# A change to a kernel

A Trainium2 kernel in raw Bass. Each change is traced through the code before it is run; then its result is given, and at the end why.

## The inputs

From the reference program:

~~~python
kernel_name = 'mk_gnn_preln_d4_gnn_r16_9c8155'
~~~

The reference program's inputs, by name, type and shape:

~~~text
x: float32 [3125, 64]
src: int32 [100000]
dst: int32 [100000]
edge_attr_64: float32 [100000, 64]
L0_gnn_W: float32 [8, 64, 64]
L0_gnn_a: float32 [8, 128, 1]
L0_gnn_merge_kernel: float32 [512, 64]
L1_gnn_w1_l: float32 [64, 64]
L1_gnn_b1: float32 [64]
L1_gnn_w1_r: float32 [64, 64]
L1_gnn_w2_l: float32 [64, 64]
L1_gnn_b2: float32 [64]
L1_gnn_w2_r: float32 [64, 64]
L2_gnn_W: float32 [64, 128]
L2_gnn_b: float32 [64]
L3_gnn_W_att: float32 [64, 512]
L3_gnn_att_src: float32 [8, 64]
L3_gnn_att_dst: float32 [8, 64]
L3_gnn_bias_att: float32 [64]
L3_gnn_W1: float32 [64, 128]
L3_gnn_b1: float32 [128]
L3_gnn_W2: float32 [128, 64]
L3_gnn_b2: float32 [64]
L3_gnn_ln1_g: float32 [64]
L3_gnn_ln1_b: float32 [64]
L3_gnn_ln2_g: float32 [64]
L3_gnn_ln2_b: float32 [64]
~~~

## The kernel

This version passes the check below. Parts that the changes do not touch are left out, as marked.

~~~python
import math
from contextlib import ExitStack
import concourse.bass as bass
from concourse import mybir
from concourse.bass import OrderedEngineSet
F32 = mybir.dt.float32
BF16 = mybir.dt.bfloat16
F16 = mybir.dt.float16
I32 = mybir.dt.int32
ALU = mybir.AluOpType
ACT = mybir.ActivationFunctionType
AX = mybir.AxisListType
N, E, F, H = 3125, 100000, 64, 8
P = 125
W = N // P
T = 4
U = 8
G = E // (P * T)
LANES = 128
HF = H * F
D = 25
V = N // D
KV = G + V - 1
UV = 12
CW = 26 * D
C = -(-E // LANES)
# ... lines 27 to 33 stand in the diff
WIDE = 112
BATCH = 16
DEEP = 6
TRAIL = DEEP - 1
TILE = 128
TILES = (E + TILE - 1) // TILE
LAST = E - (TILES - 1) * TILE
TB = (TILES + TILE - 1) // TILE
RING = 12
PACK = 16
FIELD = 8
BLK = 128
J = 16
NW = W * BLK // J
# ... lines 48 to 58 stand in the diff
NP = -(-TILES // PART)
RING3 = 320
R3 = F + 1 + H
E_PAD = TILES * TILE
STEPS2 = TILES + W - 1
KT = -(-STEPS2 // PACK) * PACK
class Own:
    def __init__(self, eng, sem):
        self.eng, self.sem, self.n = eng, sem, 0
# ... lines 68 to 72 left out
    last = steps // u - 1
# ... lines 74 to 82 left out
    with nc.Fori(1, last, 1, engines=OrderedEngineSet([eng.engine]), hint_back_edge=True) as q:
# ... lines 84 to 87 left out
def over(ap, shape):
    return ap.to_broadcast(list(shape))
class SharedSems:
    def __init__(self, nc, stack, n):
        self.nc, self.used = nc, 0
        self.all = [stack.enter_context(nc.semaphore(f"shared{i}")) for i in range(n)]
        assert [x.num for x in self.all] == list(range(self.all[0].num, self.all[0].num + n))
    def reset(self):
        if self.used:
            first = self.all[0].num
            self.nc.all_engine_barrier(sems_to_clear=range(first, first + self.used))
        self.used = 0
# ... lines 100 to 102 left out
class Scope:
    def __init__(self, nc, stack, tag, shared=None):
        self.nc, self.stack, self.tag, self.shared = nc, stack, tag, shared
        if shared:
            shared.reset()
    def sb(self, name, shape, dt=F32):
        return self.stack.enter_context(self.nc.sbuf_tensor(f"{self.tag}_{name}", shape, dt))
    def ps(self, name, shape=(128, 512)):
        return self.stack.enter_context(self.nc.psum_tensor(f"{self.tag}_{name}", list(shape), F32))
    def sem(self, name):
        return self.shared.take()
    def sems(self, name, n):
        return [self.sem(f"{name}{i}") for i in range(n)]
# ... lines 116 to 122 left out
        last = v.memset(weights[:, i:i + 1], float(2 ** (FIELD + i - 1) if i else 1))
# ... lines 124 to 127 left out
class Unpack:
    def __init__(self, nc, engine, kind, words, count):
        self.nc, self.engine, self.kind, self.words, self.count, self.last = nc, engine, kind, words, count, -1
    def window(self, k):
        assert k == self.last + 1
        self.last = k
# ... lines 134 to 150 left out
        return self.engine.snap(place).with_bounds(min_val=0, max_val=ring - 1)
# ... lines 152 to 155 left out
def layer_norm(nc, own, s, x, y, relu=True):
# ... lines 157 to 183 left out
        blank = s.sem("blank")
        block = stack.enter_context(nc.Block())
# ... lines 186 to 219 left out
        def _(dve):
            dve.wait_ge(iota_made, 1)
            nc.vector.tensor_copy(m.node_iota[:, :], ints[:, :])
            nc.vector.tensor_copy(m.step_iota[:, :], step_ints[:, 0:KV])
            nc.vector.tensor_copy(m.tile_iota[:, :], step_ints[:, :])
            nc.vector.tensor_copy(m.node_row[:, :], step_ints[:, 0:P])
            nc.vector.tensor_copy(m.window_iota[:, :], step_ints[:, 0:J])
            nc.vector.tensor_copy(m.code_iota[:, :].rearrange("p (b d) -> p b d", d=D),
                                  step_ints[0:P, 0:CW].rearrange("p (d b) -> p b d", d=D))
            nc.vector.tensor_copy(m.group_iota[:, :], group_ints[:, :])
# ... lines 230 to 238 left out
        whole = s.sb("whole", [LANES, C], I32)
# ... lines 240 to 242 left out
        own_sem, to_pe, from_pe = s.sem("dve_step"), s.sem("operands_ready"), s.sem("sums_ready")
        ps = s.ps("sums")
        block = stack.enter_context(nc.Block())
# ... lines 246 to 285 left out
        def _(pe):
            pe.wait_ge(to_pe, 1)
            nc.tensor.matmul(ps[:, 0:KV], m.ones[0:100, :], done[:, 0, :], start=True, stop=False)
            nc.tensor.matmul(ps[:, 0:KV], m.ones[0:100, :], done[:, 1, :], start=False, stop=True).then_inc(from_pe, 1)
        @block.sync
        def _(sp):
            sp.wait_ge(coded, 1)
            sp.dma_start(m.codes[:, :].rearrange("(p c) a -> p c a", p=LANES), code[:, :, :]).then_inc(codes_written, 16)
            sp.wait_ge(codes_written, 16)
# ... lines 295 to 298 left out
        count = Count(nc, s, m)
        block = stack.enter_context(nc.Block())
        tables.write(block, count)
class Count:
    def __init__(self, nc, s, m):
        self.nc, self.m = nc, m
        used = DEEP * CW + 3 * N
# ... lines 306 to 312 left out
        self.ps = [s.ps(f"count_ps{i}", (128, 2, 512)) for i in range(2)]
        self.codes_in, self.sum_out = s.sems("codes_in", DEEP), s.sems("sum_out", DEEP)
        self.hot_ready = s.sem("hot_ready")
        self.count_ready, self.sum_ready, self.go = s.sem("count_ready"), s.sem("sum_ready"), s.sem("count_go")
# ... lines 317 to 349 left out
    def values(self, table, k, n, count=UV):
        _, values = self.nc.values_load_multi_w_load_instructions(
            table[0:1, bass.ds(k, count)], engines=[mybir.EngineType.SP], min_val=0, max_val=n - 1,
            skip_runtime_bounds_check_because="order_edges counts groups and windows within their bounds")
# ... lines 354 to 381 left out
    def act(self, act):
        nc, m = self.nc, self.m
        def step(q, j):
# ... lines 385 to 393 left out
            nc.scalar.activation(self.src_hot[b][:, :, :], self.off[b][:, :, :], ACT.Relu, scale=-1.0,
                                 bias=m.ones[0:P, 0:1]).then_inc(self.src_hot_ready, 1)
# ... lines 396 to 411 left out
class Tables:
    def __init__(self, nc, s, m):
        self.nc, self.s, self.m = nc, s, m
        norm_scratch(s)
        used = DEEP * CW
        self.vec, self.h_turned = s.sb("vec", [F, 2 * H]), m.arena[0:F, used:used + N]
        self.score_rows = m.arena[0:H, used + N:used + 3 * N].rearrange("h (a n) -> h a n", a=2)
        self.ps_t = [s.ps(f"turned{i}") for i in range(2)]
        self.ps_v, self.ps_s = s.ps("vec_ps"), s.ps("score_ps")
        self.own_sem = s.sem("dve_step")
        self.h_ready, self.turned, self.copied = s.sem("h_ready"), s.sem("turned"), s.sem("copied")
# ... lines 423 to 426 left out
    def write(self, block, count):
        nc, m, s = self.nc, self.m, self.s
        @block.vector
        def _(dve):
            own = Own(dve, self.own_sem)
            v = nc.vector
            layer_norm(nc, own, s, m.x[:, :, :], m.h[:, :, :])
            v.memset(s.mean[:, 0:1], 0.0).then_inc(self.h_ready, 1)
            dve.wait_ge(self.vec_ready, 1)
            v.tensor_copy(self.vec[:, :], self.ps_v[0:F, 0:2 * H]).then_inc(self.vec_copied, 1)
            dve.wait_ge(self.scores_ready, 1)
            far = self.ps_s[0:P, 0:W * H].rearrange("p (w h) -> p w h", h=H)
            own(v.tensor_scalar(m.far_past[:, :, :], far, -0.8, None, ALU.mult))
            own(v.tensor_scalar(m.far_left[:, :, :], far, -1.0, 2.0, ALU.mult, ALU.add))
            count.dve(dve)
        @block.tensor
        def _(pe):
# ... lines 444 to 450 left out
            for c in range(self.chunks):
                if c >= 2:
                    pe.wait_ge(self.copied, c - 1)
# ... lines 454 to 456 left out
                last.then_inc(self.turned, 1)
            pe.wait_ge(self.vec_copied, 1)
            pe.wait_ge(self.copied, self.chunks)
# ... lines 460 to 471 left out
        def _(act):
            norm_root(nc, act, s, 1)
            for c in range(self.chunks):
                act.wait_ge(self.turned, c + 1)
                n = P * (min(4 * c + 4, W) - 4 * c)
                nc.scalar.activation(self.h_turned[:, 4 * c * P:4 * c * P + n], self.ps_t[c % 2][0:F, 0:n],
                                     ACT.Copy).then_inc(self.copied, 1)
            for c in range(self.chunks):
                act.wait_ge(self.rows_ready, c + 1)
                n = P * (min(4 * c + 4, W) - 4 * c)
                for a, scale in enumerate((1.0, 0.2)):
                    nc.scalar.activation(self.score_rows[:, a, 4 * c * P:4 * c * P + n], self.ps_t[c % 2][0:H, 0:n],
                                         ACT.Copy, scale=scale).then_inc(self.rows_copied, 1)
            count.act(act)
        @block.sync
        def _(sp):
            sp.wait_ge(self.rows_copied, 2 * self.chunks)
            sp.dma_start(m.score_rows.rearrange("a h n -> h a n"), self.score_rows).then_inc(self.written, 16)
# ... lines 490 to 642 stand in the diff
        self.chunks = [(w, min(AT_ONCE, W - w)) for w in range(0, W, AT_ONCE)]
        n = len(self.chunks)
        self.order = [*range(n), *range(n - HELD, n), *range(n - HELD)]
        self.first, self.per = [0, n], n
        self.loads = [x for x in range(2 * n) if not n <= x < n + HELD]
        self.buffer = {}
        for i, x in enumerate(self.loads):
# ... lines 650 to 652 left out
        arena = m.arena[0:P, :].rearrange("p (i v c) -> p i v c", i=HELD, c=CW)
        self.sb = [arena[:, i, :, :] for i in range(HELD)]
# ... lines 655 to 660 left out
        for lo, hi in ((0, WIDE), (WIDE, P)):
# ... lines 662 to 664 left out
def count_sum(nc, m, tag, turn_no, with_tiles=False):
# ... lines 666 to 668 left out
    with ExitStack() as stack:
        s = Scope(nc, stack, tag, m.shared)
        h_one = s.sb("h_one", [P, W, F + 1])
        sums = [s.sb(f"sums{i}", [F + 1, AT_ONCE * P]) for i in range(2)]
        ps = [s.ps(f"ps{i}") for i in range(2)]
        turned_ps = [s.ps(f"turned_ps{i}") for i in range(2)]
        h_ready, sums_ready, sums_copied, turned, done = (
            s.sem(n) for n in ("h_ready", "sums_ready", "sums_copied", "turned", "done"))
        tiles = Tiles(nc, s, m) if with_tiles else None
        block = stack.enter_context(nc.Block())
        if tiles:
            @block.gpsimd
            def _(pool):
                tiles.gpsimd(pool)
        @block.sync
        def _(sp):
            for c, x in enumerate(order):
                if c == HELD and tiles:
                    tiles.sp(sp)
                if c >= HELD:
                    sp.wait_ge(sums_ready, c - HELD + 1)
                if x in held.loads and x >= EARLY:
                    held.load(sp, x)
# ... lines 692 to 706 left out
        def _(act):
            for c, (w, n) in enumerate(chunks):
                act.wait_ge(sums_ready, c + 1)
                if c >= 2:
                    act.wait_ge(turned, c - 1)
                nc.scalar.activation(sums[c % 2][:, 0:n * P], ps[c % 2][0:F + 1, 0:n * P], ACT.Copy).then_inc(sums_copied, 1)
        @block.tensor
        def _(pe):
            def turn(c):
                w, n = chunks[c]
                pe.wait_ge(sums_copied, c + 1)
                if c >= 2:
                    pe.wait_ge(done, c - 1)
                for i in range(n):
                    last = nc.tensor.transpose(turned_ps[c % 2][0:P, i * (F + 1):(i + 1) * (F + 1)],
                                               sums[c % 2][:, i * P:(i + 1) * P], m.ident[0:F + 1, 0:F + 1])
                last.then_inc(turned, 1)
            pe.wait_ge(h_ready, 1)
            for c, x in enumerate(order):
                w, n = chunks[c]
                counts = held.sb[held.buffer[x]]
# ... lines 728 to 747 left out
        self.bounds, self.last = s.sb("bounds", [TILE, W - 1]), s.sb("last_of_tile", [TILE, TB])
# ... lines 749 to 755 left out
        self.ps = s.ps("tiles_ps", (128, 2, 512))
# ... lines 757 to 767 left out
        whole = self.used(TB - 1) - 1
# ... lines 769 to 778 left out
        own = Own(dve, self.step)
        self.own = own
# ... lines 781 to 808 left out
        v, m, own = self.nc.vector, self.m, self.own
# ... lines 810 to 836 left out
def tile_sum(nc, m, tag, edge_attr):
    rounds_n, batches = -(-STEPS2 // U), (TILES + U - 1) // U
    with ExitStack() as stack:
        s = Scope(nc, stack, tag, m.shared)
        rows = s.sb("rows", [TILE, RING, U, F])
        attr = s.sb("attr", [TILE, RING, U, F])
        hot = [s.sb(f"hot{i}", [TILE, U, P]) for i in range(4)]
        sum_ps = [s.ps(f"sum_ps{i}") for i in range(4)]
        hot_ready, msg_ready, sums_ready, acc_ready, zeroed = (
# ... lines 846 to 849 left out
        block = stack.enter_context(nc.Block())
# ... lines 851 to 857 left out
        def _(sp):
            for b in range(batches):
# ... lines 860 to 866 left out
                whole = n if b + 1 < batches else n - 1
                first = b * U * TILE
# ... lines 869 to 873 left out
        def _(pool):
            nc.gpsimd.memset(m.acc[:, :, 0:F], 0.0).then_inc(zeroed, 1)
            windows3.gpsimd(pool)
            for b in range(batches):
                if b >= RING:
                    pool.wait_ge(sums_ready, finished(b))
                for t in range(tiles_of(b)):
                    k = U * b + t
                    pool.indirect_dma_start(rows[:, b % RING, t, :], None, m.hidden_rows[:, :],
                                            bass.IndirectOffsetOnAxis(ap=m.tile_src[:, k:k + 1], axis=0)
                                            ).then_inc(rows_in[b % RING], 16)
        @block.vector
        def _(dve):
# ... lines 887 to 897 left out
            def accumulate(r):
                dve.wait_ge(sums_ready, r + 1)
                for k in steps_of(r):
# ... lines 901 to 903 left out
                    here, j = m.acc[:, bass.ds(window, 1), 0:F], k - U * r
                    v.tensor_tensor(here, here, sum_ps[r % 4][0:P, j * F:(j + 1) * F].unsqueeze(1),
                                    ALU.add).then_inc(acc_ready, 1)
# ... lines 907 to 922 left out
        def _(pe):
            unpack = Unpack(nc, nc.tensor, mybir.EngineType.PE, m.tile_words, W)
            for r in range(rounds_n):
# ... lines 926 to 932 left out
                if r >= 4:
                    pe.wait_ge(acc_ready, U * (r - 3))
                flat = rows[:, :, :, :].rearrange("p b t f -> p (b t) f")
                for k in steps_of(r):
                    j, place = k - U * r, unpack.place(k, unpack.window(k), U * RING)
                    last = nc.tensor.matmul(sum_ps[r % 4][0:P, j * F:(j + 1) * F], hot[r % 4][:, j, :],
                                            flat[:, bass.ds(place, 1), :].rearrange("p a f -> p (a f)"),
                                            start=True, stop=True)
# ... lines 941 to 988 stand in the diff
        self.turned_sb = s.sb(f"{tag}_sb", [128, W * P])
        self.ready, self.turned = s.sem(f"{tag}_in_ready"), s.sem(f"{tag}_turned")
        self.copied, self.out_ready = s.sem(f"{tag}_copied"), s.sem(f"{tag}_out")
        self.chunks = (W + 3) // 4
    def pe_turn(self, pe, cat, width):
        pe.wait_ge(self.ready, 1)
        for c in range(self.chunks):
            if c >= 2:
                pe.wait_ge(self.copied, c - 1)
# ... lines 998 to 1000 left out
            last.then_inc(self.turned, 1)
    def pe_out(self, pe, width, weight):
        pe.wait_ge(self.copied, self.chunks)
# ... lines 1004 to 1006 left out
        last.then_inc(self.out_ready, 1)
    def act(self, act, width):
        for c in range(self.chunks):
            act.wait_ge(self.turned, c + 1)
            n = P * (min(4 * c + 4, W) - 4 * c)
            self.nc.scalar.activation(self.turned_sb[0:width, 4 * c * P:4 * c * P + n], self.ps_t[c % 2][0:width, 0:n],
                                      ACT.Copy).then_inc(self.copied, 1)
    def banks(self):
        for b in range(4):
            n = min(8, W - 8 * b)
            yield 8 * b, n, self.ps_o[b][0:P, 0:n * F].rearrange("p (w f) -> p w f", f=F)
def finish_layer0(nc, m):
# ... lines 1019 to 1061 stand in the diff
            for x in range(EARLY):
                m.held.load(sp, x)
def finish_mean(nc, m, tag, weight, bias, kind):
    with ExitStack() as stack:
        s = Scope(nc, stack, tag, m.shared)
        norm_scratch(s)
        cat = s.sb("cat", [P, W, 2 * F])
        inv = s.sb("inv", [P, W])
        ps_t = [s.ps(f"ps_t{i}") for i in range(2)]
        ps_o = [s.ps(f"ps_o{i}") for i in range(4)]
        dense = Dense(nc, s, m, ps_t, ps_o, "dense")
        own_sem, rows_ready, written = s.sem("dve_step"), s.sem("rows_ready"), s.sem("written")
        block = stack.enter_context(nc.Block())
        @block.vector
        def _(dve):
            own, v = Own(dve, own_sem), nc.vector
# ... lines 1078 to 1083 left out
            dve.wait_ge(dense.out_ready, 1)
# ... lines 1085 to 1095 left out
            v.memset(inv[:, :], 0.0).then_inc(rows_ready, 1)
        @block.tensor
        def _(pe):
            dense.pe_turn(pe, cat, 2 * F)
            dense.pe_out(pe, 2 * F, weight)
        @block.scalar
        def _(act):
            dense.act(act, 2 * F)
            if kind == "last":
                norm_root(nc, act, s, 1)
        if kind == "last":
            @block.sync
            def _(sp):
                sp.wait_ge(rows_ready, 1)
                sp.dma_start(m.hidden_rows[:, :].rearrange("(w p) c -> p w c", p=P), m.h[:, :, :]).then_inc(written, 16)
                sp.wait_ge(written, 16)
# ... lines 1112 to 1119 left out
class Windows3:
    def __init__(self, nc, s, m):
        self.nc, self.m = nc, m
        self.dst_i, self.key = s.sb("w3_dst", [TILE, TB, TILE], I32), s.sb("w3_key", [TILE, TB, TILE])
        self.block, self.rest = s.sb("w3_block", [TILE, TB, TILE]), s.sb("w3_rest", [TILE, TB, TILE])
# ... lines 1125 to 1127 left out
        self.bounds, self.last = s.sb("w3_bounds", [TILE, NW - 1]), s.sb("w3_last", [TILE, TB])
# ... lines 1129 to 1139 left out
        self.blank, self.low, self.zero = s.sb("w3_blank", [TILE, 46, 2 * H]), s.sb("w3_low", [1, H]), s.sb("w3_zero", [BLK - P, R3])
        self.ps, self.small = s.ps("w3_ps", (128, 2, 512)), s.ps("w3_small")
# ... lines 1142 to 1144 left out
    def used(self, b):
# ... lines 1146 to 1153 left out
    def load(self, sp):
        m = self.m
        full = TILE * TILE * (TB - 1)
        whole = self.used(TB - 1) - 1
# ... lines 1158 to 1185 left out
        own = Own(dve, self.step)
        self.own = own
# ... lines 1188 to 1227 left out
        v, m, own = self.nc.vector, self.m, self.own
# ... lines 1229 to 1245 left out
        before, inside = self.small[0:P, 64:64 + W], self.small[0:P, 128:128 + W]
# ... lines 1247 to 1284 left out
        rows = s.sb("rows", [P, W, R3])
        loop = s.sb("loop", [BLK, W, H])
        ps_t = [s.ps(f"turned{i}") for i in range(2)]
        ps_v, ps_s = s.ps("vec_ps"), s.ps("score_ps")
        own_sem, h_ready, turned, copied = s.sem("dve_step"), s.sem("h_ready"), s.sem("turned"), s.sem("copied")
        vec_ready, vec_copied, scores_ready = s.sem("vec_ready"), s.sem("vec_copied"), s.sem("scores_ready")
        rows_ready, values_ready, written = s.sem("rows_ready"), s.sem("values_ready"), s.sem("written")
        block = stack.enter_context(nc.Block())
# ... lines 1293 to 1333 left out
        def _(act):
            norm_root(nc, act, s, 1)
            for c in range(chunks):
                act.wait_ge(turned, c + 1)
                n = P * (min(4 * c + 4, W) - 4 * c)
                nc.scalar.activation(h_turned[:, 4 * c * P:4 * c * P + n], ps_t[c % 2][0:F, 0:n], ACT.Copy).then_inc(copied, 1)
        @block.sync
        def _(sp):
            sp.dma_start(m.x_rows.rearrange("(w p) f -> p w f", p=P), m.x[:, :, :]).then_inc(written, 16)
            sp.wait_ge(rows_ready, 1)
            sp.dma_start(m.table3[0:N, :].rearrange("(w p) c -> p w c", p=P), rows[:, :, :]).then_inc(written, 16)
            sp.wait_ge(values_ready, 1)
            sp.dma_start(m.node_values[:, :].rearrange("(w p) c -> p w c", p=P), m.values3[:, :, :]).then_inc(written, 16)
            sp.dma_start(m.node_loop[:, :].rearrange("(w p) h -> p w h", p=BLK), loop[:, :, :]).then_inc(written, 16)
            sp.wait_ge(written, 64)
# ... lines 1349 to 1354 left out
        rows = s.sb("rows", [TILE, RING3, R3])
# ... lines 1356 to 1359 left out
        key, same, gate = s.sb("key", [PART, TILE]), s.sb("same", [PART, TILE + 1]), s.sb("gate", [PART, TILE + 1])
        in_first, in_last = s.sb("in_first", [PART, TILE]), s.sb("in_last", [PART, TILE])
        raw = s.sb("raw", [PART, TILE, 2 * H])
        z, top, spare = s.sb("z", [PART, H, TILE]), s.sb("top", [PART, H, TILE]), s.sb("spare", [TILE, H * TILE])
        near = spare[0:PART, :].rearrange("p (h e) -> p h e", h=H)
# ... lines 1365 to 1377 left out
        sum_ps = [s.ps(f"sum_ps{i}") for i in range(4)]
        own_sem = s.sem("dve_step")
        (scattered, firsts_in, found_in) = s.pool_dma_sems("pool", 3)
        keys_in, keys_blank, raw_in, loops_in = s.sems("keys_in", 3), s.sem("keys_blank"), s.sem("raw_in"), s.sem("loops_in")
# ... lines 1382 to 1385 left out
        hot_ready, sums_ready, acc_ready = (s.sem(n) for n in ("hot_ready", "sums_ready", "acc_ready"))
        less_ready, loop_exp, loop_turned, select_ready = (s.sem(n) for n in ("less_ready", "loop_exp", "loop_turned", "select_ready"))
        rows_in, base = m.rows_in, list(m.rows_base)
        block = stack.enter_context(nc.Block())
# ... lines 1390 to 1601 left out
            def sums(g):
                pe.wait_ge(hot_ready, g + 1)
                if g >= 4:
                    pe.wait_ge(acc_ready, STEPS * (g - 3))
                for k in steps_of(g):
                    i, place = k - STEPS * g, unpack.place(k, unpack.window(k), RING3)
                    last = nc.tensor.matmul(sum_ps[g % 4][:, i * (F + 1):(i + 1) * (F + 1)],
                                            hot[g % 3][:, i, :, :].rearrange("p h j -> p (h j)"),
                                            rows[:, bass.ds(place, 1), 0:F + 1].rearrange("p a f -> p (a f)"),
                                            start=True, stop=True)
                last.then_inc(sums_ready, 1)
# ... lines 1613 to 1644 left out
def finish_layer3(nc, m, io, out):
    with ExitStack() as stack:
# ... lines 1647 to 1649 left out
        turned_sb = [s.sb(f"turned_sb{i}", [F, H, BLK]) for i in range(2)]
        share = [s.sb(f"share{i}", [TILE, BLK // J, F]) for i in range(2)]
        inv = s.sb("inv", [TILE, NW])
# ... lines 1653 to 1656 left out
        value, vectors = s.sb("value", [F, H, F]), s.sb("vectors", [P, 6 * F])
        ff1, ff1_b, ff2 = s.sb("ff1", [F, 2 * F]), s.sb("ff1_b", [2 * F, 1]), s.sb("ff2", [2 * F, F])
        loaded = s.sem("loaded")
        ps_t, ps_r = [s.ps(f"heads_t{i}") for i in range(2)], [s.ps(f"own_ps{i}") for i in range(2)]
        ps_o = [s.ps(f"heads_o{i}") for i in range(4)]
        dense1 = Dense(nc, s, m, ps_t, ps_o, "ffn")
        own_sem, own_in, acc_ready, turned = s.sem("dve_step"), s.sem("own_in"), s.sem("acc_ready"), s.sem("heads_turned")
        copied, heads_out, share_used = s.sem("heads_copied"), s.sem("heads_out"), s.sem("share_used")
# ... lines 1665 to 1667 left out
        block = stack.enter_context(nc.Block())
# ... lines 1669 to 1718 left out
            def turn(w):
                pe.wait_ge(acc_ready, w + 1)
                for a in range(2):
                    if w:
                        pe.wait_ge(copied, 2 * w + a - 1)
                    for i in range(per // 2):
                        last = nc.tensor.transpose(ps_t[a][0:F, i * TILE:(i + 1) * TILE],
                                                   m.acc[:, w * per + a * per // 2 + i, 0:F], m.ident[:, :])
                    last.then_inc(turned, 1)
# ... lines 1728 to 1755 left out
        def _(act):
# ... lines 1757 to 1767 left out
            for c in range(chunks):
                act.wait_ge(ff_psum, c + 1)
                n = P * (min(4 * c + 4, W) - 4 * c)
                nc.scalar.activation(hidden[:, 4 * c * P:4 * c * P + n], ps_t[c % 2][:, 0:n], ACT.Relu,
                                     bias=ff1_b[:, 0:1]).then_inc(ff_ready, 1)
# ... lines 1773 to 1790 left out
def program(nc, io, out):
    m = Memory()
    with ExitStack() as stack:
        def sb(name, shape, dt=F32):
            return stack.enter_context(nc.sbuf_tensor(name, shape, dt))
        def ints(name, shape):
            return sb(name, shape, I32)
        m.ident, m.ones, m.upto = (sb(n, [128, 128]) for n in ("ident", "ones", "upto"))
# ... lines 1799 to 1811 left out
        m.counts = dram("counts", (V + DEEP, P, CW))
        m.score_rows, m.table3 = dram("score_rows", (2, H, N)), dram("table3", (N + BLK - P, R3))
# ... lines 1814 to 1817 left out
        m.shared = SharedSems(nc, stack, 48)
        with ExitStack() as first:
            def first_sb(name, shape, dt=F32):
                return first.enter_context(nc.sbuf_tensor(name, shape, dt))
# ... lines 1822 to 1824 left out
            m.rows = first_sb("rows", [P, 3 * F])
            m.tile_iota, m.node_row, m.step_iota = (first_sb(n, [TILE, k]) for n, k in (
                ("tile_iota", KT), ("node_row", P), ("step_iota", KV)))
            m.sums = first_sb("sums", [P, W, F + 1])
            m.tile_rel = first.enter_context(nc.sbuf_tensor("tile_rel", [TILE, KT], F32))
            m.tile_words = first.enter_context(nc.sbuf_tensor("tile_words", [1, KT // PACK], I32))
            with ExitStack() as held:
                m.arena = held.enter_context(nc.sbuf_tensor("arena", [128, HELD * AT_ONCE * V // W * CW], F32))
                m.held = Counts(nc, held, m)
                with ExitStack() as layer0:
                    def layer0_sb(name, shape, dt=F32):
                        return layer0.enter_context(nc.sbuf_tensor(name, shape, dt))
                    m.wt0, m.at0, m.merge = layer0_sb("wt0", [F, HF]), layer0_sb("at0", [F, 2 * H]), layer0_sb("merge", [F, H, F])
                    m.last_key = layer0_sb("last_key", [100, 2], I32)
                    m.node_iota = layer0_sb("node_iota", [P, P])
                    m.group_iota = layer0_sb("group_iota", [100, 2])
                    m.far_past, m.far_left = layer0_sb("far_past", [P, W, H]), layer0_sb("far_left", [P, W, H])
                    with ExitStack() as early:
                        def early_sb(name, shape, dt=F32):
                            return early.enter_context(nc.sbuf_tensor(name, shape, dt))
                        m.src_run, m.dst_run = early_sb("src_run", [LANES, C], I32), early_sb("dst_run", [LANES, C], I32)
                        m.code_iota = early_sb("code_iota", [P, CW], F16)
                        m.fine = Memory()
                        m.fine.group_f, m.fine.window_f, m.fine.first, m.fine.same = (
                            early_sb(f"fine_{n}", [128, KV]) for n in ("group_f", "window_f", "first", "same"))
                        m.fine.group, m.fine.place = early_sb("fine_group", [1, KV], I32), early_sb("fine_place", [1, KV + TRAIL], I32)
# ... lines 1851 to 1857 stand in the diff
                count_sum(nc, m, "l1a", 0, with_tiles=True)
                finish_mean(nc, m, "l1a_end", m.sage1[:, :], m.rows[:, 0:F], "hidden")
                count_sum(nc, m, "l1b", 1)
                finish_mean(nc, m, "l1b_end", m.sage2[:, :], m.rows[:, F:2 * F], "last")
            tile_sum(nc, m, "l2", io["edge_attr"])
            finish_mean(nc, m, "l2_end", m.edge_w[:, :], m.rows[:, 2 * F:3 * F], "edges")
            tables3(nc, m)
        m.acc = stack.enter_context(nc.sbuf_tensor("acc3", [TILE, NW, F + 1], F32))
        attend3(nc, m)
        finish_layer3(nc, m, io, out)
def kernel(**inputs):
# ... lines 1869 to 1872 left out
    a0, w0 = a["L0_gnn_a"], a["L0_gnn_W"]
# ... lines 1874 to 1899 left out
~~~

## The check

Each version is built for the chip and then run in the instruction-level simulator with its race detector on. The run must end, and the outputs must be finite and agree with the reference within bounds. A version can fail by a data race, a semaphore race, a deadlock, NaN or inf, wrong values, a read of memory that it has not written, or a refusal by the build. The simulator fills memory that was never written with NaN and refuses most reads of bytes that still belong to an earlier tile. The race detector takes semaphore waits and drains, with what follows from them, as order. Queue order serves between TensorE's matmuls and transposes, except in the row-tile case below; on another engine it does not order a compute instruction's write after an earlier compute instruction's read, whatever the distance. It also counts as data races, when nothing orders them, two engines on one PSUM bank and 32-partition quadrant, reads included; two matmuls from different row tiles of one tiling mode into one bank and quadrant; and two Pool instructions in which different Q7 cores both read or both write the same 16 partitions, the cores being counted from each operand's start partition. A wait on an engine's compute instruction covers its earlier compute instructions. Most reads of SBUF or PSUM bytes last written under another tensor's name are refused, padding included.

## Change 1, to the kernel above

~~~diff
--- before.py
+++ after.py
@@ -27,7 +27,6 @@
 REST = E - (LANES - 1) * C
 PADS = LANES * C - E
 FAR = 1.0e30
-BLOCK = 5
 AT_ONCE = 2
 HELD = 4
 EARLY = 2
@@ -48,11 +47,11 @@
 STEPS3 = TILES + NW - 1
 KJ = -(-STEPS3 // PACK) * PACK
 STEPS = 4
-BLOCKS = [(0, 4), (4, 4), (8, 4), (12, 4), (16, 3), (19, 3), (22, 3)]
-WIDEST = 4
-IN_BANK = 7
-BANKS = -(-WIDEST * H // IN_BANK)
-ZS = 4
+BLOCKS = [(0, 7), (7, 6), (13, 6), (19, 6)]
+WIDEST = 7
+PAIR = 2
+IN_BANK = 4
+ZS = 6
 RAWS = 4
 LOWEST = math.exp(-4.0)
 PART = 64
@@ -490,153 +489,218 @@
             count.sp(sp)
             sp.wait_ge(self.written, 16)
 def attend(nc, m, tag):
-    steps = [(b, w) for b in range(len(BLOCKS)) for w in range(W)]
+    blocks = [(p, w0, n) for p in range(0, H, PAIR) for w0, n in BLOCKS]
+    steps = [(b, w) for b in range(len(blocks)) for w in range(W)]
     with ExitStack() as stack:
         s = Scope(nc, stack, tag, m.shared)
-        size = H * WIDEST * P
-        near, near_less = (m.arena[0:P, i * size:(i + 1) * size] for i in range(2))
-        z = [m.arena[0:P, 2 * size:3 * size], *(s.sb(f"z{i}", [P, size]) for i in range(1, ZS))]
-        raw = [s.sb(f"raw{i}", [P, P // D, WIDEST * D]) for i in range(RAWS)]
-        laid = [m.arena[0:P, 3 * size + i * WIDEST * P:3 * size + (i + 1) * WIDEST * P] for i in range(2)]
+        size, used = WIDEST * P, 0
+        z, near, raw, laid = [], [], [], []
+        for group, n, columns in ((z, ZS, PAIR * size), (near, 2, 2 * PAIR * size), (raw, RAWS, size), (laid, 2, size)):
+            for i in range(n):
+                group.append(m.arena[0:P, used:used + columns])
+                used += columns
+        sums = [m.arena[0:F + 1, used:used + PAIR * size], s.sb("sums", [F + 1, PAIR * size])]
+        used += PAIR * size
+        share = m.arena[0:P, used:used + PAIR * WIDEST * F].rearrange("p (h w f) -> p h w f", h=PAIR, f=F)
+        value = s.sb("value", [F + 1, H, F + 1])
+        inv = s.sb("inv", [P, PAIR, WIDEST])
         h_one = m.sums
-        count_ps = [s.ps(f"count_ps{i}") for i in range(2)]
-        sum_ps = [s.ps(f"sum_ps{i}") for i in range(BANKS)]
-        near_in, raw_in = s.sem("near_in"), s.sems("raw_in", RAWS)
+        count_ps, sum_ps = s.ps("count_ps", (128, 2, 512)), s.ps("sum_ps", (128, 4, 512))
+        head_ps = s.ps("head_ps", (128, PAIR, 512))
+        near_in, raw_in = s.sems("near_in", 2), s.sems("raw_in", RAWS)
         h_ready, laid_out, added, bent, raised = (s.sem(n) for n in ("h_ready", "laid_out", "added", "bent", "raised"))
         count_ready, weighed, summed, evicted = (s.sem(n) for n in ("count_ready", "weighed", "summed", "evicted"))
+        blank, value_ready, value_copied = s.sem("blank"), s.sem("value_ready"), s.sem("value_copied")
+        heads_ready, inv_ready, shared, gathered, kept = (
+            s.sem(n) for n in ("heads_ready", "inv_ready", "shared", "gathered", "kept"))
         block = stack.enter_context(nc.Block())
-        half = H // 2
-        def width(k):
-            return BLOCKS[steps[k][0]][1] * P
-        def scores(k, a=None):
-            heads = z[k % ZS][:, 0:H * width(k)].rearrange("p (h n) -> p h n", h=H)
-            return heads if a is None else heads[:, a * half:(a + 1) * half, :]
-        def units(n, bank):
-            return [i * H + h for h in range(H) for i in range(n) if (i * H + h) // IN_BANK == bank]
-        def opening(n, bank):
-            return units(n, bank)[0]
-        def closing(n, bank):
-            return units(n, bank)[-1]
+        def count(k):
+            return blocks[steps[k][0]][2]
+        def scores(k):
+            return z[k % ZS][:, 0:PAIR * count(k) * P].rearrange("p (h n) -> p h n", h=PAIR)
+        def near_rows(b):
+            return near[b % 2][:, 0:2 * PAIR * blocks[b][2] * P].rearrange("p (a h n) -> p a h n", a=2, h=PAIR)
         @block.sync
         def _(sp):
             def load_near(b):
-                w0, n = BLOCKS[b]
-                if b:
-                    sp.wait_ge(added, W * b)
-                for a, rows in enumerate((near, near_less)):
-                    sp.dma_start(rows[:, 0:H * n * P].rearrange("p (h n) -> p h n", h=H),
-                                 m.score_rows[a, :, w0 * P:(w0 + n) * P].partition_broadcast(P)).then_inc(near_in, 16)
+                p, w0, n = blocks[b]
+                if b >= 2:
+                    sp.wait_ge(added, W * (b - 1))
+                for a in range(2):
+                    sp.dma_start(near_rows(b)[:, a, :, :],
+                                 m.score_rows[a, p:p + PAIR, w0 * P:(w0 + n) * P].partition_broadcast(P)).then_inc(near_in[b % 2], 16)
             def load_raw(k):
                 b, w = steps[k]
-                w0, n = BLOCKS[b]
+                p, w0, n = blocks[b]
                 if k >= RAWS:
                     sp.wait_ge(laid_out, k - RAWS + 1)
+                to = raw[k % RAWS][:, 0:n * P].rearrange("p (v c) -> p v c", c=n * D)
                 for lo, hi in ((0, WIDE), (WIDE, P)):
-                    sp.dma_start(raw[k % RAWS][lo:hi, :, 0:n * D],
+                    sp.dma_start(to[lo:hi, :, :],
                                  m.counts[w * (P // D):(w + 1) * (P // D), lo:hi, w0 * D:(w0 + n) * D].rearrange("v i c -> i v c")
                                  ).then_inc(raw_in[k % RAWS], 16)
             load_near(0)
             for k, (b, w) in enumerate(steps):
                 load_raw(k)
-                if w == 0 and b:
-                    load_near(b)
+                if w == RAWS and b + 1 < len(blocks):
+                    load_near(b + 1)
         @block.gpsimd
         def _(pool):
+            g = nc.gpsimd
+            g.memset(value[:, :, :], 0.0).then_inc(blank, 1)
+            pool.wait_ge(blank, 1)
+            g.memset(value[F:F + 1, :, F:F + 1], 1.0).then_inc(blank, 1)
+            pool.wait_ge(blank, 2)
+            def gather(b):
+                p, w0, n = blocks[b]
+                here = m.gathered[:, w0:w0 + n, :]
+                pool.wait_ge(shared, b + 1)
+                if p == 0:
+                    g.tensor_tensor(here, share[:, 0, 0:n, :], share[:, 1, 0:n, :], ALU.add).then_inc(gathered, 1)
+                    return
+                g.tensor_tensor(here, here, share[:, 0, 0:n, :], ALU.add).then_inc(kept, 1)
+                pool.wait_ge(kept, b - len(BLOCKS) + 1)
+                g.tensor_tensor(here, here, share[:, 1, 0:n, :], ALU.add).then_inc(gathered, 1)
             for k, (b, w) in enumerate(steps):
                 pool.wait_ge(raw_in[k % RAWS], 32 * (k // RAWS + 1))
                 if k >= 2:
                     pool.wait_ge(count_ready, k - 1)
-                n = BLOCKS[b][1]
-                nc.gpsimd.tensor_copy(laid[k % 2][:, 0:n * P].rearrange("p (b v d) -> p b v d", b=n, d=D),
-                                      raw[k % RAWS][:, :, 0:n * D].rearrange("p v (b d) -> p b v d", d=D)).then_inc(laid_out, 1)
+                n = count(k)
+                g.tensor_copy(laid[k % 2][:, 0:n * P].rearrange("p (b v d) -> p b v d", b=n, d=D),
+                              raw[k % RAWS][:, 0:n * P].rearrange("p (v b d) -> p b v d", b=n, d=D)).then_inc(laid_out, 1)
+                if b and w == 5:
+                    gather(b - 1)
+            gather(len(blocks) - 1)
         @block.vector
         def _(dve):
             v = nc.vector
             def add(k):
                 b, w = steps[k]
                 if w == 0:
-                    dve.wait_ge(near_in, 32 * (b + 1))
+                    dve.wait_ge(near_in[b % 2], 32 * (b // 2 + 1))
                 if k >= ZS:
-                    dve.wait_ge(summed, 2 * (k - ZS + 1))
-                n = width(k)
-                for h in range(H):
-                    last = v.scalar_tensor_tensor(z[k % ZS][:, h * n:(h + 1) * n], near_less[:, h * n:(h + 1) * n],
-                                                  m.far_past[:, w, h:h + 1], near[:, h * n:(h + 1) * n], ALU.add, ALU.max)
+                    dve.wait_ge(summed, k - ZS + 1)
+                rows = near_rows(b)
+                for i in range(PAIR):
+                    h = blocks[b][0] + i
+                    last = v.scalar_tensor_tensor(scores(k)[:, i, :], rows[:, 1, i, :], m.far_past[:, w, h:h + 1], rows[:, 0, i, :],
+                                                  ALU.add, ALU.max)
                 last.then_inc(added, 1)
-            def weigh(k, a):
-                if a == 0:
-                    dve.wait_ge(count_ready, k + 1)
-                dve.wait_ge(raised, 2 * k + a + 1)
-                counts = over(count_ps[k % 2][0:P, 0:width(k)].unsqueeze(1), (P, half, width(k)))
-                v.scalar_tensor_tensor(scores(k, a), scores(k, a), LOWEST, counts, ALU.max, ALU.mult).then_inc(weighed, 1)
-            def evict(b):
-                w0, n = BLOCKS[b]
-                dve.wait_ge(summed, 2 * W * (b + 1))
-                for i in range(-(-n * H // IN_BANK)):
-                    first, units = w0 * H + IN_BANK * i, min(IN_BANK, n * H - IN_BANK * i)
-                    got = sum_ps[i][0:P, 0:units * (F + 1)].rearrange("p (u f) -> p u f", f=F + 1)
-                    v.tensor_copy(m.acc[:, first * F:(first + units) * F].rearrange("p (u f) -> p u f", f=F), got[:, :, 0:F])
-                    last = v.tensor_copy(m.acc[:, W * HF + first:W * HF + first + units], got[:, :, F])
-                last.then_inc(evicted, 1)
+            def weigh(k):
+                dve.wait_ge(raised, k + 1)
+                dve.wait_ge(count_ready, k + 1)
+                n = count(k)
+                for c in range(2):
+                    lo, hi = IN_BANK * c * P, min(IN_BANK * (c + 1), n) * P
+                    here = scores(k)[:, :, lo:hi]
+                    last = v.scalar_tensor_tensor(here, here, LOWEST, over(count_ps[0:P, c, 0:hi - lo].unsqueeze(1), (P, PAIR, hi - lo)),
+                                                  ALU.max, ALU.mult)
+                last.then_inc(weighed, 1)
+            def divide(b):
+                n = blocks[b][2]
+                got = head_ps[0:P, :, 0:n * (F + 1)].rearrange("p h (w f) -> p h w f", f=F + 1)
+                dve.wait_ge(heads_ready, b + 1)
+                v.tensor_scalar(inv[:, :, 0:n], got[:, :, :, F], 1e-30, None, ALU.max).then_inc(inv_ready, 1)
+                dve.wait_ge(inv_ready, 2 * b + 1)
+                v.reciprocal(inv[:, :, 0:n], inv[:, :, 0:n]).then_inc(inv_ready, 1)
+                dve.wait_ge(inv_ready, 2 * b + 2)
+                if b:
+                    dve.wait_ge(gathered, b)
+                v.tensor_tensor(share[:, :, 0:n, :], got[:, :, :, 0:F], over(inv[:, :, 0:n].unsqueeze(3), (P, PAIR, n, F)),
+                                ALU.mult).then_inc(shared, 1)
             v.memset(h_one[:, :, F:F + 1], 1.0)
             v.tensor_copy(h_one[:, :, 0:F], m.h[:, :, :]).then_inc(h_ready, 1)
-            add(0)
-            add(1)
+            for k in range(3):
+                add(k)
             for k, (b, w) in enumerate(steps):
-                new_block = w + 2 == W
-                if k + 2 < len(steps) and not new_block:
-                    add(k + 2)
-                if w == 0 and b:
-                    evict(b - 1)
-                weigh(k, 0)
-                weigh(k, 1)
-                if k + 2 < len(steps) and new_block:
-                    add(k + 2)
-            evict(len(BLOCKS) - 1)
+                weigh(k)
+                if k + 3 < len(steps):
+                    add(k + 3)
+                if b and w == 4:
+                    divide(b - 1)
+            divide(len(blocks) - 1)
         @block.scalar
         def _(act):
-            for k in range(len(steps)):
-                w, n = steps[k][1], width(k)
+            def bend(k):
+                b, w = steps[k]
                 act.wait_ge(added, k + 1)
-                for a in range(2):
-                    for h in range(a * half, (a + 1) * half):
-                        here = z[k % ZS][:, h * n:(h + 1) * n]
-                        last = nc.scalar.activation(here, here, ACT.Relu, scale=-1.0, bias=m.far_left[:, w, h:h + 1])
-                    last.then_inc(bent, 1)
-                for a in range(2):
-                    act.wait_ge(bent, 2 * k + a + 1)
-                    nc.scalar.activation(scores(k, a), scores(k, a), ACT.Exp, scale=-1.0).then_inc(raised, 1)
+                for i in range(PAIR):
+                    h = blocks[b][0] + i
+                    here = scores(k)[:, i, :]
+                    last = nc.scalar.activation(here, here, ACT.Relu, scale=-1.0, bias=m.far_left[:, w, h:h + 1])
+                last.then_inc(bent, 1)
+            def rise(k):
+                act.wait_ge(bent, k + 1)
+                nc.scalar.activation(scores(k), scores(k), ACT.Exp, scale=-1.0).then_inc(raised, 1)
+            def evict(b):
+                n = PAIR * blocks[b][2]
+                act.wait_ge(summed, W * (b + 1))
+                if b >= 2:
+                    act.wait_ge(heads_ready, b - 1)
+                whole, rest = n // IN_BANK, n % IN_BANK
+                last = nc.scalar.activation(sums[b % 2][:, 0:whole * IN_BANK * P].rearrange("f (c n) -> f c n", c=whole),
+                                            sum_ps[0:F + 1, 0:whole, 0:IN_BANK * P], ACT.Copy)
+                if rest:
+                    last = nc.scalar.activation(sums[b % 2][:, whole * IN_BANK * P:n * P], sum_ps[0:F + 1, whole, 0:rest * P], ACT.Copy)
+                last.then_inc(evicted, 1)
+            act.wait_ge(value_ready, 1)
+            act.wait_ge(blank, 2)
+            nc.scalar.activation(value[0:F, :, 0:F], head_ps[0:F, 0, :].rearrange("p (h f) -> p h f", h=H), ACT.Copy).then_inc(value_copied, 1)
+            bend(0)
+            for k, (b, w) in enumerate(steps):
+                if k + 1 < len(steps):
+                    bend(k + 1)
+                rise(k)
+                if b and w == 0:
+                    evict(b - 1)
+            evict(len(blocks) - 1)
         @block.tensor
         def _(pe):
+            for h in range(H):
+                last = nc.tensor.matmul(head_ps[0:F, 0, h * F:(h + 1) * F], m.wt0[:, h * F:(h + 1) * F], m.merge[:, h, :],
+                                        start=True, stop=True)
+            last.then_inc(value_ready, 1)
             def turn_counts(k):
                 pe.wait_ge(laid_out, k + 1)
-                if k >= 2:
-                    pe.wait_ge(weighed, 2 * (k - 1))
-                for i in range(BLOCKS[steps[k][0]][1]):
-                    last = nc.tensor.transpose(count_ps[k % 2][0:P, i * P:(i + 1) * P], laid[k % 2][:, i * P:(i + 1) * P],
-                                               m.ident[0:P, 0:P])
+                if k:
+                    pe.wait_ge(weighed, k)
+                for i in range(count(k)):
+                    o = i % IN_BANK * P
+                    last = nc.tensor.transpose(count_ps[0:P, i // IN_BANK, o:o + P], laid[k % 2][:, i * P:(i + 1) * P], m.ident[0:P, 0:P])
                 last.then_inc(count_ready, 1)
-            def sums(k, a):
+            def add_up(k):
                 b, w = steps[k]
-                n = BLOCKS[b][1]
-                pe.wait_ge(weighed, 2 * k + a + 1)
-                if w == 0 and a == 0 and b:
+                n = PAIR * count(k)
+                pe.wait_ge(weighed, k + 1)
+                if w == 0 and b:
                     pe.wait_ge(evicted, b)
-                for h in range(a * half, (a + 1) * half):
-                    for i in range(n):
-                        u = i * H + h
-                        bank, o = u // IN_BANK, u % IN_BANK * (F + 1)
-                        last = nc.tensor.matmul(sum_ps[bank][0:P, o:o + F + 1], z[k % ZS][:, (h * n + i) * P:(h * n + i + 1) * P],
-                                                h_one[:, w, :], start=(w == 0 and u == opening(n, bank)),
-                                                stop=(w == W - 1 and u == closing(n, bank)))
+                for c in range(-(-n // IN_BANK)):
+                    lo, hi = c * IN_BANK * P, min((c + 1) * IN_BANK, n) * P
+                    last = nc.tensor.matmul(sum_ps[0:F + 1, c, 0:hi - lo], h_one[:, w, :], z[k % ZS][:, lo:hi],
+                                            start=(w == 0), stop=(w == W - 1))
                 last.then_inc(summed, 1)
+            def heads(b):
+                p, _, n = blocks[b]
+                pe.wait_ge(evicted, b + 1)
+                if b:
+                    pe.wait_ge(shared, b)
+                else:
+                    pe.wait_ge(value_copied, 1)
+                for i in range(PAIR):
+                    for w in range(n):
+                        o = (i * n + w) * P
+                        last = nc.tensor.matmul(head_ps[0:P, i, w * (F + 1):(w + 1) * (F + 1)], sums[b % 2][:, o:o + P], value[:, p + i, :],
+                                                start=True, stop=True)
+                last.then_inc(heads_ready, 1)
             pe.wait_ge(h_ready, 1)
             turn_counts(0)
-            for k in range(len(steps)):
+            for k, (b, w) in enumerate(steps):
                 if k + 1 < len(steps):
                     turn_counts(k + 1)
-                sums(k, 0)
-                sums(k, 1)
+                add_up(k)
+                if b and w == 2:
+                    heads(b - 1)
+            heads(len(blocks) - 1)
 class Counts:
     def __init__(self, nc, stack, m):
         self.nc, self.m = nc, m
@@ -941,48 +1005,6 @@
                 last.then_inc(sums_ready, 1)
         for b in range(batches):
             m.rows_base[b % RING] += 16 * tiles_of(b)
-def by_head(acc, w):
-    return acc[:, w * HF:(w + BLOCK) * HF].rearrange("p (w h f) -> p w h f", h=H, f=F)
-class Heads:
-    def __init__(self, nc, s, m):
-        self.nc, self.s, self.m = nc, s, m
-        self.ps_t = [s.ps(f"heads_t{i}") for i in range(2)]
-        self.ps_o = [s.ps(f"heads_o{i}") for i in range(4)]
-        self.turned_sb = [s.sb(f"heads_sb{i}", [128, 4 * P]) for i in range(2)]
-        self.acc_ready, self.turned = s.sem("heads_acc_ready"), s.sem("heads_turned")
-        self.copied, self.out_ready = s.sem("heads_copied"), s.sem("heads_out")
-    def pe(self, pe, value):
-        nc, m = self.nc, self.m
-        def turn(w):
-            if w % BLOCK == 0:
-                pe.wait_ge(self.acc_ready, w // BLOCK + 1)
-            if w >= 2:
-                pe.wait_ge(self.copied, w - 1)
-            for c in range(4):
-                last = nc.tensor.transpose(self.ps_t[w % 2][:, c * P:(c + 1) * P], m.acc[:, w * HF + c * 128:w * HF + (c + 1) * 128],
-                                           m.ident[0:P, 0:P])
-            last.then_inc(self.turned, 1)
-        turn(0)
-        for w in range(W):
-            if w + 1 < W:
-                turn(w + 1)
-            pe.wait_ge(self.copied, w + 1)
-            for c in range(4):
-                last = nc.tensor.matmul(self.ps_o[w // 8][0:P, (w % 8) * F:(w % 8 + 1) * F],
-                                        self.turned_sb[w % 2][:, c * P:(c + 1) * P], value[:, c, :],
-                                        start=(c == 0), stop=(c == 3))
-            last.then_inc(self.out_ready, 1)
-    def act(self, act):
-        for w in range(W):
-            act.wait_ge(self.turned, w + 1)
-            if w >= 2:
-                act.wait_ge(self.out_ready, w - 1)
-            self.nc.scalar.activation(self.turned_sb[w % 2][:, :], self.ps_t[w % 2][:, 0:4 * P],
-                                      ACT.Copy).then_inc(self.copied, 1)
-    def banks(self):
-        for b in range(4):
-            n = min(8, W - 8 * b)
-            yield 8 * b, n, self.ps_o[b][0:P, 0:n * F].rearrange("p (w f) -> p w f", f=F)
 class Dense:
     def __init__(self, nc, s, m, ps_t, ps_o, tag):
         self.nc, self.m, self.ps_t, self.ps_o = nc, m, ps_t, ps_o
@@ -1019,43 +1041,16 @@
     with ExitStack() as stack:
         s = Scope(nc, stack, "l0end", m.shared)
         norm_scratch(s)
-        heads = Heads(nc, s, m)
-        value = s.sb("value", [128, 4, F])
-        inv = s.sb("inv", [P, W, H])
-        y = s.sb("y", [P, W, F])
-        value_ps = s.ps("value_ps")
-        own_sem, value_ready, value_copied = s.sem("dve_step"), s.sem("value_ready"), s.sem("value_copied")
+        own_sem = s.sem("dve_step")
         block = stack.enter_context(nc.Block())
         @block.vector
         def _(dve):
             own, v = Own(dve, own_sem), nc.vector
-            own(v.tensor_scalar(inv[:, :, :], m.acc[:, W * HF:W * (HF + H)].rearrange("p (w h) -> p w h", h=H), 1e-30, None, ALU.max))
-            own(v.reciprocal(inv[:, :, :], inv[:, :, :]))
-            for w in range(0, W, BLOCK):
-                v.tensor_tensor(by_head(m.acc, w), by_head(m.acc, w), over(inv[:, w:w + BLOCK, :].unsqueeze(3), (P, BLOCK, H, F)),
-                                ALU.mult).then_inc(heads.acc_ready, 1)
-            dve.wait_ge(heads.out_ready, W)
-            for w0, n, out in heads.banks():
-                yb = y[:, w0:w0 + n, :]
-                own(v.tensor_copy(yb, out))
-                own(v.scalar_tensor_tensor(yb, yb, 0.2, yb, ALU.mult, ALU.max))
-                own(v.tensor_tensor(m.x[:, w0:w0 + n, :], m.x[:, w0:w0 + n, :], yb, ALU.add))
+            own(v.scalar_tensor_tensor(m.gathered[:, :, :], m.gathered[:, :, :], 0.2, m.gathered[:, :, :], ALU.mult, ALU.max))
+            own(v.tensor_tensor(m.x[:, :, :], m.x[:, :, :], m.gathered[:, :, :], ALU.add))
             layer_norm(nc, own, s, m.x[:, :, :], m.h[:, :, :])
-        @block.tensor
-        def _(pe):
-            for h in range(H):
-                o, c = (h % 2) * F, h // 2
-                last = nc.tensor.matmul(value_ps[o:o + F, c * F:(c + 1) * F], m.wt0[:, h * F:(h + 1) * F],
-                                        m.merge[:, h, :], start=True, stop=True)
-            last.then_inc(value_ready, 1)
-            pe.wait_ge(value_copied, 1)
-            heads.pe(pe, value)
         @block.scalar
         def _(act):
-            act.wait_ge(value_ready, 1)
-            nc.scalar.activation(value[:, :, :], value_ps[:, 0:4 * F].rearrange("p (c f) -> p c f", f=F),
-                                 ACT.Copy).then_inc(value_copied, 1)
-            heads.act(act)
             norm_root(nc, act, s, 1)
         @block.sync
         def _(sp):
@@ -1851,7 +1846,7 @@
                         set_up(nc, m, io)
                         order_edges(nc, m)
                         count_and_tables(nc, m)
-                    m.acc = m.arena[0:P, EARLY * AT_ONCE * V // W * CW:]
+                    m.gathered = layer0_sb("gathered", [P, W, F])
                     attend(nc, m, "l0")
                     finish_layer0(nc, m)
                     m.acc = m.sums
~~~

### Trace

1. The hunks in order.
 - Constants: BLOCK goes; BLOCKS becomes (0,7),(7,6),(13,6),(19,6); PAIR=2, IN_BANK=4, ZS=6.
 - `attend`: z, near, raw, laid, one `sums` and `share` are cut from `m.arena`. New SBUF: `sums`, `value`, `inv`. PSUM: `count_ps`, `sum_ps`, `head_ps`. There are 16 blocks of 25 steps and new semaphores. Every engine's loop changes.
 - `by_head` and `Heads` are removed.
 - `finish_layer0` loses its head matmuls, `value`, `y` and `inv`, and reads `m.gathered`.
 - `program`: `m.acc` over the arena becomes `m.gathered`, a layer0 tensor [P, W, F].

2. Space. The arena has 4*2*125//25*650 = 26000 columns. size = 875: z 6*1750 = 10500; near 2*3500 gives 17500; raw 4*875 gives 21000; laid gives 22750; sums 1750 gives 24500; share 2*7*64 = 896 gives 25396. It fits without overlap. Outside the arena 7000 + 2080 + 56 + 6400 bytes are added, while three z tiles of 16000 and four raw tiles of 2000 go. PSUM is 2+4+2 = 8 banks, and the count_and_tables scope also lists 4+2+1+1 = 8. Semaphores: 2+4+5+4+3+5 = 23 of 48.

3. SP. `load_near(b)` raises `near_in[b % 2]` by 32, and `add` waits 32*(b//2+1): b=0 32, b=1 32 on the other, b=2 64, b=15 256. Could load 2 overwrite near[0] early? It waits `added` >= 25, all of block 0. Could it fill a count belonging to load 0? The adds it waits for themselves waited for 32. Raw slot k%4 waits `laid_out` >= k-3, so the two DMAs of one slot are alone in flight. The raw view has n*125 = 5*(n*25) columns, matching `v i c`; the largest column is 25*25 = 625 of 650.

4. Pool. The full memset of `value` uses cores from partition 0; the second starts at partition 64, so core 0 writes where core 4 wrote. `blank` 1 is waited before it and 2 after it, so neither the earlier memset nor the later tensor_copy is unordered against it. laid[k%2] is overwritten after `count_ready` >= k-1, the turn of k-2.

5. Layout and values. `add_up` has lhsT h_one [125,65] and rhs z [125, up to 500], giving [65, 500] in one bank. For n=14: chunks 4,4,4,2; for n=12: 4,4,4. `start` falls at w=0 of each bank, and no second group opens in that bank during the block. Evict: whole=3, rest=2 or 0, so the columns of `sums` are unit*125 and `heads` reads o=(i*n+w)*P, the same order as z's `(h n)`. Rows 0..63 hold features, row 64 the denominator.
 `value[f,h,g]` is wt0_h.T @ merge_h, the product the removed code built; [64,64] is 1 and the other border entries are 0. head_ps column F is then the denominator. Dividing after the linear map equals dividing before. 7*65 = 455 columns fit a bank, and the initial value matmuls fill exactly 512.

6. sum_ps and count_ps. Does PE write while another engine reads? `turn_counts(k)` waits `weighed` >= k, after both DVE reads of k-1. `weigh(k)` waits `count_ready` >= k+1. `add_up` at w=0 waits `evicted` >= b, and `evict(b)` waits `summed` >= 25(b+1). The Trainium skill asks for guarding per bank and quadrant; those waits give it. The weigh slices are 0:500 and 500:875 (or 750), matching count banks of four and three (or two). Only one input of that instruction is in PSUM.

7. head_ps. `heads(0)` waits `value_copied`, so the ACT read of bank 0 is finished, and `value` is complete because ACT had waited `blank` 2. `heads(b)` waits `shared` >= b, the last read by divide(b-1). `divide(b)` waits `heads_ready` >= b+1. Matmuls with start=True in one bank clear bits only (the Trainium skill, PSUM page), and none of these accumulates.

8. `inv` on DVE. divide(b) rewrites it after divide(b-1) read it, with no direct wait. Is the write ordered after the read? `heads_ready` >= b+1 comes from heads(b), which waited `shared` >= b, raised by that very reader. Ordered. In-instruction chain: inv_ready 2b+1 and 2b+2, so 1,2 for b=0 and 31,32 for b=15.

9. `share` and `gathered`. divide(b) waits `gathered` >= b before writing share, so both Pool reads of b-1 are complete. gather(4) reads what gather(0) wrote on Pool. Its wait is only `shared` >= 5; divide(4) had waited `gathered` >= 4, which covers gather(0). `kept` is waited at b-3: 1 for b=4, 12 for b=15, the twelfth increment. All 25 windows are written by blocks 0..3 before any in-place add. All operands are SBUF fp32, legal for Pool.

10. z and sums reuse. `add(k)` waits `summed` >= k-5, so add_up(k-6) has read the slot; 3 adds run ahead. ACT: `bend` waits `added`, `rise` waits `bent` >= k+1, `weigh` waits `raised`. sums[b%2] is rewritten after `heads_ready` >= b-1, that is heads(b-2).

11. Deadlock at K=25b. ACT at K: bend(K+1) needs add(K+1), issued at DVE iteration K-2; rise(K); evict(b-1) needs add_up(K-1), which depends on weigh(K-1). PE at K: turn_counts(K+1) needs weigh(K), hence rise(K), which precedes evict; then add_up(K) gets `evicted`. PE at K+2: heads(b-1) needs evict(b-1) and divide(b-2), long done. DVE at K+4: weigh(K+4), add(K+7) needing summed K+2, then divide(b-1) needing heads(b-1); PE reached it with laid_out K+4 and weighed K+3, both available. Pool at K+5 has already copied step K+5 and waits for divide(b-1). SP at K+4 waits `added` >= K, met. Tail: evict(15), heads(15), divide(15), gather(15) form a chain with `gathered` >= 15 given at K+5 of block 15. No cycle. At the start, ACT waits on PE's value matmuls and Pool's memsets, neither of which waits on ACT.

12. `divide` shapes: [125,2,n,64] with PSUM strides 512,65,1 and inv strides 7,1,0, three free dims each, within the ISA's pattern size. One PSUM input.

13. `finish_layer0`: its Scope resets with an all-engine barrier, since semaphores were used; then leaky and add each pass through `own`. The 0.2 slope and x update match the removed per-bank code. The early held loads go to the arena, no longer read there. `m.wt0` and `m.merge` live in layer0; their load is in left-out lines. Other uses of removed names, if any, also lie in left-out lines.

14. Weighing: no fault was met. The riskiest accesses are DVE's rewrite of `inv` and Pool's read-modify-write of `m.gathered`; they are closed by `pe.wait_ge(shared, b)` with `heads_ready`, and by `dve.wait_ge(gathered, b)` followed by `pool.wait_ge(shared, b + 1)`. The forecast is a pass.

Verdict before the run: it passes the check (chance of passing: 87 in 100).

### Result

The version passed the check.

## Why change 1 passed

A near version failed with a data race:

~~~text
RaceCondition: Serialization hazard (Pool instruction with Q7 core 0 writing SBUF partitions 64-79 then Pool instruction with Q7 core 4 writing SBUF partitions 64-79): the earlier instruction is Pool instruction #16 and engine Pool is only synchronized with Pool instructions through #15 when the current instruction issues; two Q7 cores both reading, or both writing, the same 16 SBUF partitions at the same time can corrupt data and hang the Pool engine (seen on trn2 hardware). Make the Pool engine wait for the earlier instruction's completion before it issues the current one.
Earlier instruction:
[cut]
~~~

From that version to this one:

~~~diff
--- before.py
+++ after.py
@@ -551,4 +551,5 @@
             pool.wait_ge(blank, 1)
             g.memset(value[F:F + 1, :, F:F + 1], 1.0).then_inc(blank, 1)
+            pool.wait_ge(blank, 2)
             def gather(b):
                 p, w0, n = blocks[b]
~~~

The easiest place to break is Pool's opening. `g.memset(value[F:F + 1, :, F:F + 1], 1.0)` starts at partition 64, and the Q7 cores are counted from an operand's start partition, so core 0 writes there. The full memset of `value` starts at partition 0 and covers 65 partitions, and each `laid` copy starts at 0 and covers 125, so in both core 4 writes the block that starts at partition 64. The small memset therefore needs a completed-instruction wait on both sides: `pool.wait_ge(blank, 1)` before it and `pool.wait_ge(blank, 2)` after it.

The near version lacks only the second. Its message has core 0 writing partitions 64-79 first, as instruction #16, and core 4 second, with Pool synchronized only through #15. That order fits the small memset followed by, most likely, the first `g.tensor_copy(laid[k % 2]...`; the later instruction is cut from the message. The two write different tensors, so the clash lies in the partitions, not in the bytes. The wait on `raw_in` before the copy follows DMAs and says nothing about the memset. The deciding rule comes from the check and the message. The Trainium skill's GPSIMD page supports its basis: consecutive Pool instructions are no barrier between cores.

On a chip. No chip run of this version is shown, and a pass in the simulator leaves that open.

The trace in hindsight. The forecast was right. Step 4 decided it: it names core 0 against core 4 at partition 64 and both `blank` waits, including the one whose removal fails. The result settles, for the checker, the `inv` rewrite of step 8, the read-modify-write of `m.gathered` in step 9 and the absence of a cycle in step 11. Step 14 ranks those two accesses as riskiest and leaves out the one the near run breaks, though step 4 had closed it. Step 13 left the load of `m.wt0` and `m.merge`, and other uses of removed names, to left-out lines; the pass settles both for the build and simulator.

To carry over. When a Pool instruction with a nonzero start partition is added among Pool instructions that start at partition 0, count the Q7 cores from each operand's start and check for a completion wait both before and after it, even where the tensors differ.
